# A change to a kernel

A Trainium2 kernel in raw Bass. Each change is traced through the code before it is run; then its result is given, and at the end why.

## The inputs

From the reference program:

~~~python
kernel_name = 'mk_flamingo_gated_d2_seqx_r4_41f237'
~~~

The reference program's inputs, by name, type and shape:

~~~text
x: float32 [2, 1024, 256]
ctx_1024: float32 [2, 77, 256]
fside_BxSxS2_0: float32 [2, 1024, 77]
g_xattn: float32 [2]
g_ffn: float32 [2]
L0_xattn_w_q: float32 [256, 256]
L0_xattn_w_k: float32 [256, 256]
L0_xattn_w_v: float32 [256, 256]
L0_xattn_w_o: float32 [256, 256]
L0_ffn_w1: float32 [1024, 256]
L0_ffn_w2: float32 [256, 1024]
L1_xattn_Wq: float32 [256, 256]
L1_xattn_bq: float32 [256]
L1_xattn_Wk: float32 [256, 256]
L1_xattn_bk: float32 [256]
L1_xattn_Wv: float32 [256, 256]
L1_xattn_bv: float32 [256]
L1_xattn_Wo: float32 [256, 256]
L1_xattn_bo: float32 [256]
L1_xattn_distance_scaling: float32 []
L1_ffn_router_w: float32 [8, 256]
L1_ffn_router_b: float32 [8]
L1_ffn_w1: float32 [8, 256, 1024]
L1_ffn_b1: float32 [8, 1024]
L1_ffn_w2: float32 [8, 1024, 256]
L1_ffn_b2: float32 [8, 256]
L1_ffn_gamma: float32 [256]
L1_ffn_beta: float32 [256]
~~~

## The kernel

This version passes the check below. Parts that the changes do not touch are left out, as marked.

~~~python
import numpy as np
from contextlib import ExitStack
import concourse.bass as bass
from concourse import mybir
F32, F16 = mybir.dt.float32, mybir.dt.float16
ALU = mybir.AluOpType
ACT = mybir.ActivationFunctionType
AX = mybir.AxisListType
B, S, D, H, KEYS, HID = 2, 1024, 256, 16, 77, 1024
HD = D // H
N = B * S
NT = N // 128
UR = 256
NU = N // UR
UPB = NU // B
DK = D // 128
FK = HID // 128
HH = H // 2
TPH = 5
KR = -(-HH * KEYS // TPH)
KC = KR * TPH
VW = HD + 1
VH0 = [t * KR // KEYS for t in range(TPH)]
VHN = [min(HH, ((t + 1) * KR - 1) // KEYS + 1) - VH0[t] for t in range(TPH)]
SLOTS = max(VHN)
GH = 4
QB = 2 * HD
QM = 3 * QB
# ... lines 29 to 35 stand in the diff
SK = 16.0
SSC = SY * SK / HD ** -0.5
SM = 1024.0
SV = 64.0
# ... lines 40 to 45 left out
def build(nc, io):
    es = ExitStack()
    with es:
        def sb(name, shape, dt=F32):
            return es.enter_context(nc.sbuf_tensor(name, shape, dt))
        def sem(name):
            return es.enter_context(nc.semaphore(name))
        id32 = sb("id32", [128, 128])
# ... lines 54 to 56 left out
        hmask = sb("hmask", [128, HH], F16)
        selb = sb("selb", [128, KC], F16)
        sel = selb[0:KEYS, :]
        pmask = sb("pmask", [128, 2])
# ... lines 61 to 63 left out
        wraw = {}
# ... lines 65 to 69 left out
        whl = {}
        for w in "qo":
            whl[1, w] = [sb(f"w{w}1_{p}", [128, DK, D], F16) for p in ("hi", "lo")]
        tw_raw = sb("tw_raw", [128, 2, DK * HID])
        tw1_raw = tw_raw[:, 0, :].rearrange("p (c n) -> p c n", c=DK)
        tw2_raw = tw_raw[:, 1, :].rearrange("p (c n) -> p c n", c=FK)
        ew1_raw = space[:, 0:2 * HID].rearrange("p (c n) -> p c n", c=DK)
        ew2_raw = space[:, 2 * HID:].rearrange("p (c n) -> p c n", c=FK)
# ... lines 78 to 83 stand in the diff
        orow = sb("orow", [128, 2, D])
        NSC = 5
        bc = sb("bc", [128, NSC + 2 * D])
# ... lines 87 to 93 left out
        bN = sb("bN", [128, NT, KEYS], F16)
        bb = sb("bb", [128, N], F16)
        bT = [bb[0:KEYS, :], sb("bT_lo", [KEYS, N], F16)]
        k32 = sb("k32", [128, DK, B * KEYS])
        ksp = [sb(f"ksp_{p}", [128, DK, B * KEYS], F16) for p in ("hi", "lo")]
# ... lines 99 to 107 stand in the diff
        xTf = sb("xTf", [128, NU, DK, UR])
        xTs = xTf[:, :, :, :].rearrange("p u c r -> p (u c r)").bitcast(F16).rearrange(
            "p (u a c r) -> p u a c r", u=NU, a=2, c=DK)
        q = [sb(f"q_{p}", [128, 2, DK, UR], F16) for p in ("hi", "lo")]
        mx = sb("mx", [128, 2, H + 128]);
        mT = sb("mT", [H, 2, UR], F16)
        p32b = sb("p32", [128, 4 * 2 * UR])
        p32 = p32b[0:KR, :].rearrange("p (n t r) -> p n t r", n=4, t=2)
        pp = [sb(f"pp_{p}", [128, 2 * 2 * TPH * UR], F16) for p in ("hi", "lo")]
# ... lines 117 to 130 left out
        ehT = [t[:, 0:2 * FK * UR].rearrange("p (a c r) -> p a c r", a=2, c=FK) for t in pp]
        y32, xgb = [hq1[:, i, :].rearrange("p (a j d) -> p a j d", a=2, j=2) for i in (0, 1)]
        def psum(name, banks):
            return es.enter_context(nc.psum_tensor(name, [128, banks, 512], F32))
        psD2, psBE, psA = psum("psD", 2), psum("psBE", 2), psum("psA", 4)
# ... lines 136 to 141 stand in the diff
            return (psD2, psBE)[n % 2][:, :, :].rearrange("p b c -> p (b c)")
        def hTps(j):
            return psA[:, j, :][:, :].bitcast(F16)[:, 0:FK * 128].rearrange("p (c r) -> p c r", c=FK)
# ... lines 145 to 152 left out
        d_x = [sem(f"d_x{u}") for u in range(NU)]
        d_ctx = sem("d_ctx"); d_row = sem("d_row"); d_col = sem("d_col")
        d_w = {k: sem(f"d_w{k[1]}{k[0]}") for k in wraw}
        d_tw1 = sem("d_tw1"); d_tw2 = sem("d_tw2"); d_ew1 = sem("d_ew1"); d_ew2 = sem("d_ew2")
        d_dist = sem("d_dist")
        d_out = [sem(f"d_out{i}") for i in (0, 1)]
# ... lines 159 to 168 stand in the diff
        n_dve, n_pool = [0], [0]
        s_var = sem("s_var"); s_rs = sem("s_rs")
        class Stage:
            def __init__(self, tag, names):
                self.s = {n: sem(f"{n}_{tag}") for n in names.split()}
            def __getitem__(self, n):
                return self.s[n]
        A = [Stage(f"a{l}", "pq pm pmT psc ppv poT pwo pxT qhi qlo mx mTc exp phi plo norm oTh oTl res fac app xn dq q1 xTh xTl")
             for l in (0, 1)]
# ... lines 178 to 184 stand in the diff
        def parts(u):
            return [xTs[:, u, i, :, :] for i in (0, 1)]
        block = es.enter_context(nc.Block())
        @block.sync
        def _(sp):
            def load_x(u):
                sp.dma_start(xs[:, 2 * u:2 * u + 2, :],
                             io["x"][u * UR:(u + 1) * UR, :].rearrange("(t p) d -> p t d", p=128)).then_inc(d_x[u], 16)
# ... lines 193 to 218 stand in the diff
                if l == 1 and u == 0:
                    sp.wait_ge(A[0]["psc"], 5 * NU)
                ge(sp, a["psc"], 5 * (u - NQ + 1))
                for p in (0, 2):
# ... lines 223 to 229 stand in the diff
            def shift_rows(l, u):
# ... lines 231 to 238 stand in the diff
            load_x(1)
            load_w(0, "qvo")
            for u in (2, 3):
                load_x(u)
            sp.dma_start(distN[:, :, :], io["distN"].rearrange("(t p) k -> p t k", p=128)).then_inc(d_dist, 16)
            sp.dma_start(distT[:, :], io["distT"]).then_inc(d_dist, 16)
# ... lines 245 to 257 stand in the diff
            sp.dma_start(tw2_raw[:, :, :], io["tw2"].rearrange("(c p) n -> p c n", p=128)).then_inc(d_tw2, 16)
            query_blocks(0, 1)
            shift_rows(0, 1)
            query_blocks(0, 2)
            load_w(1, "kv")
            shift_rows(0, 2)
            query_blocks(0, 3)
            load_w(1, "qo")
            shift_rows(0, 3)
            for u in range(4, NU):
                query_blocks(0, u)
# ... lines 269 to 275 stand in the diff
            sp.dma_start(ew2_raw[:, :, :], io["ew2"][0].rearrange("(c p) n -> p c n", p=128)).then_inc(d_ew2, 16)
            for u in range(NU):
                query_blocks(1, u)
                shift_rows(1, u)
            for u in range(NU):
                sp.wait_ge(E["out"], u + 1)
                sp.dma_start(io["out"][u * UR:(u + 1) * UR, :].rearrange("(t p) d -> p t d", p=128),
                             y32[:, u % 2, :, :]).then_inc(d_out[u % 2], 16)
            for i in (0, 1):
                sp.wait_ge(d_out[i], 16 * NU // 2)
        @block.gpsimd
        def _(pool):
            def link(i):
                n_pool[0] += 1
                i.then_inc(c_pool, 1)
                pool.wait_ge(c_pool, n_pool[0])
            def diag(t, v):
# ... lines 293 to 306 stand in the diff
            def factors(n, scale):
                rsqrt(n)
                g = lns[:, n % 4, :, :]
                pool.wait_ge(s_rs, n + 1)
                link(nc.gpsimd.tensor_tensor(g[:, 2, :], g[:, 1, :], g[:, 1, :], ALU.mult))
# ... lines 312 to 327 left out
            def normalise(n, out, u, scale):
                g = factors(n, scale)
                link(nc.gpsimd.tensor_tensor(out, xs[:, 2 * u:2 * u + 2, :],
                                             mv[:, n % 4, :, 0:1].to_broadcast([128, 2, D]), ALU.subtract))
                return nc.gpsimd.tensor_tensor(out, out, g[:, 5, :].unsqueeze(2).to_broadcast([128, 2, D]), ALU.mult)
            nc.gpsimd.memset(epsc[:, 1:2], 1e-9)
            nc.gpsimd.memset(epsc[:, 3:4], MAGIC)
            nc.gpsimd.memset(epsc[:, 4:5], MAGICQ)
# ... lines 336 to 359 stand in the diff
            link(nc.gpsimd.affine_select(out=selv, in_=selv, compare_op=ALU.not_equal, fill=SM, base=0,
                                         pattern=[[0, HH], [-1, KEYS]], channel_multiplier=1))
            nc.gpsimd.affine_select(out=selv[:, :, 0:BLO], in_=selv[:, :, 0:BLO], compare_op=ALU.not_equal, fill=SM,
                                    base=-KEYS, pattern=[[0, HH], [-1, BLO]], channel_multiplier=1)
# ... lines 364 to 370 stand in the diff
            for t in range(TPH):
                v = vm[:, t, :]
                at = KR * t - KEYS * VH0[t]
                link(nc.gpsimd.affine_select(out=v, in_=v, compare_op=ALU.is_ge, fill=0.0, base=at,
                                             pattern=[[-KEYS, SLOTS]], channel_multiplier=1))
                i = nc.gpsimd.affine_select(out=v, in_=v, compare_op=ALU.is_ge, fill=0.0, base=KEYS - 1 - at,
                                            pattern=[[KEYS, SLOTS]], channel_multiplier=-1)
                if t < TPH - 1:
                    link(i)
            i.then_inc(s_const, 1)
            diag(id16, 1.0)
            def plo(l, u, r):
# ... lines 383 to 388 left out
                nc.gpsimd.tensor_tensor(pl[:, u % 2, 2 * r:2 * r + 2, :], p32[:, n % 4, :, :],
                                        ph[:, u % 2, 2 * r:2 * r + 2, :], ALU.subtract).then_inc(a["plo"], 1)
# ... lines 391 to 396 left out
            for s in range(NU + 4):
# ... lines 398 to 402 left out
                if s == 3:
                    diag(idm, SM)
            pool.wait_ge(s_gsc, 3)
# ... lines 406 to 414 stand in the diff
                                        orow[:, 0:1, :].to_broadcast([128, 2, D]), ALU.add).then_inc(F["xb"], 1)
            pool.wait_ge(s_tw, 8)
            for s in range(NU + 4):
                attn_slot(1, s)
            for u in range(NU):
# ... lines 420 to 425 left out
                nc.gpsimd.tensor_tensor(xnk[:, 2 * u:2 * u + 2, :], xnk[:, 2 * u:2 * u + 2, :],
                                        orow[:, 1:2, :].to_broadcast([128, 2, D]), ALU.add).then_inc(E["xb"], 1)
                factors_dve(4 * NU + u, E["fac"])
        @block.scalar
        def _(act):
# ... lines 431 to 437 stand in the diff
                        i = a_(k32[:, c, :], src, ACT.Copy, scale=SK)
                    else:
                        i = a_(k32[:, c, :], src, ACT.Identity, scale=SK, bias=bks[:, c:c + 1])
                i.then_inc(s_k32, 1)
            def tables_v(l):
                act.wait_ge(s_vp, l + 1)
                ge(act, s_v, l)
                a_(v32[:, :, :], psA[0:KEYS, 1 - l, :].rearrange("p (b d) -> p b d", b=B), ACT.Copy,
                   scale=SV).then_inc(s_v32, 1)
            def xT_hi(stage, u, bank=psX):
                act.wait_ge(stage["pxT"], u + 1)
                a_(xTs[:, u, 0, :, :], bank[:, :].rearrange("p (c r) -> p c r", c=DK), ACT.Copy).then_inc(stage["xTh"], 1)
            def ln0_transposed(u):
                act.wait_ge(L0["pxT"], u + 1)
                a_(xTf[:, u, :, :].rearrange("p c r -> p (c r)"), (psG if u == 1 else lnb(u))[:, :],
# ... lines 453 to 478 stand in the diff
                for j in (0, 1):
# ... lines 480 to 486 stand in the diff
                if (s, r) in ((1, 4), (2, 4), (3, 1)):
                    ln0_transposed(2 * s + 1)
# ... lines 489 to 492 left out
                if s == 1 and r in (0, 2):
                    act.wait_ge(d_dist, 32)
                    t, b_ = ((distN, epsc[:, 1:2]), (distT, epsc[0:KEYS, 1:2]))[r // 2]
                    a_(t, t, ACT.Ln, bias=b_).then_inc(s_ln, 1)
                if s == 2 and r == 5:
                    act.wait_ge(d_row, 16 * 7)
                    a_(gate[:, :], bc[:, 0:4], ACT.Tanh).then_inc(s_gate, 1)
                if s in (2, 3) and r == 5:
                    k = s - 2
                    raw, w, d = ((tw1_raw, tw1, d_tw1), (tw2_raw, tw2, d_tw2))[k]
                    act.wait_ge(d, 16)
                    a_(w[:, :, :], raw[:, :, :], ACT.Abs, accum_out=wsum[:, k:k + 1]).then_inc(s_abs, 1)
                t = slice(r // 3 * NT // 2, (r // 3 + 1) * NT // 2)
                c = slice(r // 3 * N // 2, (r // 3 + 1) * N // 2)
                if s == 5 and r in (1, 4):
                    act.wait_ge(s_ln, 2)
                    act.wait_ge(s_gsc, 3)
                    a_(bN[:, t, :], distN[:, t, :], ACT.Copy, scale=dcol[:, 0:1])
                if s == 6 and r in (1, 4):
# ... lines 512 to 517 stand in the diff
                    act.wait_ge(d, 16)
                    act.wait_ge(F["pm1"], 2 * NU) if s == 3 else act.wait_ge(F["pm2"], NU)
                n = w[0].shape[1] // 2
                i = r // 3
                a_(w[0][:, i * n:(i + 1) * n, :], raw[:, i * n:(i + 1) * n, :], ACT.Copy, scale=SW).then_inc(s_sph, 1)
# ... lines 523 to 532 left out
            def outputs_hi(l, u):
# ... lines 534 to 536 left out
                a_((oTf[:, u % 2, :, :], oTs[:, u % 2, 0, :, :])[l], psX[:, :].rearrange("p (c r) -> p c r", c=DK),
                   ACT.Copy).then_inc(a["oTh"], 1)
# ... lines 539 to 658 left out
            def expert_hidden(u, steps=range(4)):
                e = E
                if u == 0:
                    act.wait_ge(s_spl, 6)
                act.wait_ge(A[1]["ppv"], min(2 * (NU - 1 + u), 2 * NU))
                ge(act, e["pm2"], u - 1)
                for r in steps:
# ... lines 666 to 668 left out
                    for i2 in (0, 1):
                        c = 2 * r + i2
                        i = a_(ehT[0][:, u % 2, c, :], eps_(n)[:, i2 * UR:(i2 + 1) * UR], ACT.Relu,
                               scale=1.0 / SW, bias=b1s[:, c:c + 1])
                        i = a_(eh32[:, n % 4, i2, :], eps_(n)[:, i2 * UR:(i2 + 1) * UR], ACT.Relu,
# ... lines 674 to 682 stand in the diff
                    ln0_transposed(2 * s + 2)
                if s == 2:
# ... lines 685 to 707 left out
        def _(dve):
            v = nc.vector
            def link(i):
                n_dve[0] += 1
                i.then_inc(c_dve, 1)
                dve.wait_ge(c_dve, n_dve[0])
# ... lines 714 to 729 left out
            def apply(n, out, src, r):
                for j in (0, 1):
                    i = v.tensor_scalar(out[:, j, :], src[:, j, :], mv[:, n % 4, j, 0:1], r[:, j:j + 1],
                                        ALU.subtract, ALU.mult)
                return i
            def xT_lo(stage, u, bank=psX):
                dve.wait_ge(stage["xTh"], u + 1)
                v.tensor_tensor(xTs[:, u, 1, :, :], bank[:, :].rearrange("p (c r) -> p c r", c=DK),
# ... lines 738 to 746 stand in the diff
                    dve.wait_ge(A[0]["pm"], 6 * NU)
                v.tensor_tensor(kt[:, c, b, 0:HH * KEYS].rearrange("p (h k) -> p h k", h=HH),
                                ksp[0][:, c:c + 1, b * KEYS:(b + 1) * KEYS].to_broadcast([128, HH, KEYS]),
                                hmask[:, :].unsqueeze(2).to_broadcast([128, HH, KEYS]), ALU.mult).then_inc(s_kt, 1)
            def tables_v(l, step):
                if step == 0:
                    dve.wait_ge(s_v32, l + 1)
                    ge(dve, s_vop, 4 * l)
                    link(v.tensor_copy(vsp[0][:, :, 0:D], v32[:, :, :]))
                    v.tensor_tensor(vsp[1][:, :, 0:D], v32[:, :, :], vsp[0][:, :, 0:D], ALU.subtract).then_inc(s_v, 1)
                    return
                b, hf = divmod(step - 1, 2)
                dve.wait_ge(s_vop, 4 * l + step)
# ... lines 760 to 763 left out
                i.then_inc(s_vo, 1)
                v.tensor_scalar(vo[:, b, hf, :, :, HD], vm[:, :, :], SM * SONE, None, ALU.mult).then_inc(s_vo, 1)
# ... lines 766 to 768 left out
            def ln0_apply(u, r):
                ge(dve, L0["pxT"], u - 1)
# ... lines 771 to 793 stand in the diff
                if (s, r) == (0, 1):
                    queries_lo(0, 0)
                if (s, r) == (0, 4):
                    key_rows()
            def small_columns(r):
                if r == 0:
                    dve.wait_ge(s_gate, 1)
                    dve.wait_ge(d_row, 16 * 7)
                    dve.wait_ge(d_col, 16 * 4)
# ... lines 803 to 821 left out
            def ternary_round(k, i):
                raw, w = [t[:, :, :].rearrange("p c n -> p (c n)")[:, i * 512:(i + 1) * 512]
# ... lines 824 to 826 left out
                v.scalar_tensor_tensor(w, raw, wrs[:, 0, k:k + 1], w, ALU.is_gt, ALU.subtract).then_inc(s_tw, 1)
# ... lines 828 to 832 left out
            def expert_weights_low(k, i):
                raw, w = ((ew1_raw, ew1), (ew2_raw, ew2))[k]
# ... lines 835 to 880 left out
            def divide(l, u):
# ... lines 882 to 886 left out
                v.tensor_tensor(o32[:, u % 2, :, :].rearrange("p j (h d) -> p j h d", h=H), banks[:, :, :, 0:HD],
                                rec[:, :, :].unsqueeze(3).to_broadcast([128, 2, H, HD]), ALU.mult).then_inc(a["norm"], 1)
            def attn_slot(l, s, ln):
                a = A[l]
                for r in range(6):
                    j, k = divmod(r, 3)
                    if s < NU:
                        n = 6 * s + r
                        hn = (6, 6, 4)[k]
# ... lines 896 to 903 stand in the diff
                    if r == (1 if s < NU else 0) and 0 <= s - 4 < NU:
                        residual_stats(l, s - 4, ln)
# ... lines 906 to 910 left out
                    if r == 3 and l == 1 and 0 <= u < NU:
                        dve.wait_ge(a["oTh"], u + 1)
                        v.tensor_tensor(oTs[:, u % 2, 1, :, :], psX[:, :].rearrange("p (c r) -> p c r", c=DK),
                                        oTs[:, u % 2, 0, :, :], ALU.subtract).then_inc(a["oTl"], 1)
# ... lines 915 to 922 left out
                    if l == 0 and s == 1 and 1 <= r < 5:
                        if r == 1:
                            dve.wait_ge(s_const, C_VM)
# ... lines 926 to 1044 left out
            for u in (NU - 2, NU - 1):
                expert_sum(u)
                expert_norm(u)
# ... lines 1048 to 1053 stand in the diff
                        i = tr(bank[:, c * UR + j * 128:c * UR + j * 128 + 128], src[:, j, c * 128:(c + 1) * 128], id32[:, :])
# ... lines 1055 to 1067 stand in the diff
                pe.wait_ge(d_w[l, "v"], 16)
                if l == 1:
                    pe.wait_ge(d_col, 16 * 4)
                    pe.wait_ge(A[0]["xTh"], NU - 4)
                    pe.wait_ge(s_k32, 2)
# ... lines 1073 to 1079 left out
                i.then_inc(s_vp, 1)
            def tables_vo(l, k):
                b, hf = divmod(k, 2)
                if k == 0:
                    pe.wait_ge(s_v, l + 1)
                else:
                    pe.wait_ge(s_vo, 8 * l + 2 * k - 1)
# ... lines 1087 to 1094 left out
                i.then_inc(s_vop, 1)
            def ln0_transposes(u):
# ... lines 1097 to 1099 left out
                if u == 3:
                    pe.wait_ge(s_v32, 1)
                x_transposes(xn[:, u % 2, :, :], L0["pxT"], lnb(u))
            tables_k(0)
            pe.wait_ge(s_const, C_ID)
            ln0_transposes(0)
            ln0_transposes(1)
            def scores(l, u, r):
# ... lines 1108 to 1110 left out
                if r == 0:
                    pe.wait_ge(d_q[u % NQ], QN[l] * (u // NQ + 1) + l * QN[0] * len(range(u % NQ, NU, NQ)))
                    if u == 0:
# ... lines 1114 to 1120 stand in the diff
                rows = QL if l == 0 else QL + KEYS - BLO
                for k in (0, 1):
                    hf, t = divmod(2 * r + k, TPH)
                    o = psD[n % 2][0:KR, k * UR:(k + 1) * UR]
                    first = k == 0
                    if l == 1:
# ... lines 1127 to 1133 stand in the diff
            def maxima(l, u, r):
                a, b = A[l], u // UPB
                j, k = divmod(r, 3)
                n = 6 * u + r
                if r == 0:
                    pe.wait_ge(a["qhi"], u + 1)
                    if u == 0:
                        pe.wait_ge(s_kt, 4 * l + 2)
                    if u == UPB:
                        pe.wait_ge(s_kt, 4 * l + 4)
# ... lines 1144 to 1146 left out
                hn = (6, 6, 4)[k]
                first = True
                if l == 1:
# ... lines 1150 to 1158 stand in the diff
                a, b = A[l], u // UPB
                if not 0 <= u < NU:
                    return
                if j == 0:
                    if u == 0:
                        pe.wait_ge(s_vo, 8 * l + 8)
# ... lines 1165 to 1170 left out
                for hf in (0, 1):
                    for t in range(TPH):
                        h0, hn = hf * HH + VH0[t], VHN[t]
# ... lines 1174 to 1183 left out
            def project(l, u):
# ... lines 1185 to 1188 left out
                for j in (0, 1):
                    o = psX[:, j * D:(j + 1) * D]
                    rows_ = slice(j * 128, (j + 1) * 128)
                    first = j == 0
                    for c in range(DK):
                        if l == 0:
                            i = mm(o, oTf[:, u % 2, c, rows_], wraw[0, "o"][:, c, :], start=first,
                                   stop=(j == 1 and c == DK - 1))
                            first = False
                            continue
                        for x_, w_ in ((0, 0), (0, 1), (1, 0)):
                            i = mm(o, oTs[:, u % 2, x_, c, rows_], whl[1, "o"][w_][:, c, :], start=first,
                                   stop=(j == 1 and c == DK - 1 and x_ == 1))
                            first = False
                i.then_inc(a["pwo"], 1)
            def queries(l, u):
# ... lines 1205 to 1211 left out
                    ge(pe, a["xTl"], u - 5)
                xh, xl = parts(u)
# ... lines 1214 to 1220 stand in the diff
                        for x_, w_ in ((xh, 0), (xl, 0), (xh, 1)):
                            i = mm(psQ[:, c * UR:(c + 1) * UR], w[w_][:, k, c * 128:(c + 1) * 128], x_[:, k, :],
                                   start=(c == 0 and k == 0 and x_ is xh and w_ == 0), stop=(c == k == DK - 1 and w_ == 1))
                i.then_inc(a["pq"], 1)
            def input_transposed(l, u):
# ... lines 1226 to 1234 left out
                if l == 0 and u == NU - 5:
                    pe.wait_ge(s_k32, 2)
# ... lines 1237 to 1272 left out
            def attn_slot(l, s):
                a = A[l]
                for r in range(6):
# ... lines 1276 to 1300 left out
                    if l == 0 and s == 4 and r == 0:
# ... lines 1302 to 1304 left out
                        mm(psQ[:, 0:2], ones32[:, :], wsum[:, :], start=True, stop=True).then_inc(s_wsp, 1)
                    if r == 4 and 0 <= s - 3 < NU:
                        if s == 3 and l == 0:
                            pe.wait_ge(d_w[0, "o"], 16)
# ... lines 1309 to 1316 left out
                    ln0_transposes(2 * s + 2)
            def before(l, u):
# ... lines 1319 to 1325 stand in the diff
                    if l == 1:
                        pe.wait_ge(s_const, C_IDM)
# ... lines 1328 to 1346 left out
            def ternary_transposed(u):
                f = F
                if u == 0:
                    pe.wait_ge(s_v32, 2)
# ... lines 1351 to 1456 left out
def kernel(**inputs):
# ... lines 1458 to 1478 left out
    io = {k: nc.dram_tensor(f"in_{k}", v.shape, mybir.dt.from_np(v.dtype), kind="ExternalInput").ap()
          for k, v in arrays.items()}
    io["out"] = nc.dram_tensor("out_0", (N, D), F32, kind="ExternalOutput").ap()
# ... lines 1482 to 1484 left out
~~~

## The check

Each version is built for the chip and then run in the instruction-level simulator with its race detector on. The run must end, and the outputs must be finite and agree with the reference within bounds. A version can fail by a data race, a semaphore race, a deadlock, NaN or inf, wrong values, a read of memory that it has not written, or a refusal by the build. The simulator fills memory that was never written with NaN and refuses most reads of bytes that still belong to an earlier tile.

## Change 1, to the kernel above

~~~diff
--- before.py
+++ after.py
@@ -29,7 +29,10 @@
 QL = QM + 2
 BLO = 128 - KEYS
 NQ = 3
-QN = (16 * (3 * GH + 2), 16 * (3 * GH + 3))
+QN = (16 * 5, 16 * 6)
+KW = 2 * KR
+KS = 2 * KEYS - KR
+MP = ((0, 5, 2), (5, 8, 1), (1, 4, 2))
 SX = 16.0
 SW = 16.0
 SY = SX * SW
@@ -78,6 +81,7 @@
         ew1 = [sb(f"ew1_{p}", [128, DK, HID], F16) for p in ("hi", "lo")]
         ew2 = [sb(f"ew2_{p}", [128, FK, D], F16) for p in ("hi", "lo")]
         tw1, tw2 = ew1[0], ew2[0]
+        wqp, wkp = [ew1[1][:, i, :].bitcast(F32).rearrange("p (k n) -> p k n", k=DK) for i in (0, 1)]
         bq_c = sb("bq_c", [128, DK]); bk_c = sb("bk_c", [128, DK]); b1_c = sb("b1_c", [128, FK])
         bqs = sb("bqs", [128, DK]); bks = sb("bks", [128, DK]); b1s = sb("b1s", [128, FK])
         bv_r = sb("bv_r", [1, D])
@@ -99,9 +103,10 @@
         v32 = sb("v32", [KEYS, B, D])
         vsp = [sb(f"vsp_{p}", [KEYS, B, D + HD], F16) for p in ("hi", "lo")]
         kt = sb("kt_hi", [128, DK, B, KC], F16)
-        kml = sb("km_lo", [128, DK, B, 2 * KEYS], F16)
-        ktb = sb("ktb", [128, DK * B, GH, 2 * KR], F16)
-        qb = sb("qb", [128, NQ, DK, GH, UR], F16)
+        km = sb("km", [128, 2, DK * B, KW], F16)
+        ktb = sb("ktb", [128, GH, DK * B, KW], F16)
+        ktbf = ktb[:, :, :, :].rearrange("p g n w -> p (g n w)")
+        qb = sb("qb", [128, NQ, GH, DK, UR], F16)
         vo = sb("vo", [KR, B, 2, TPH, SLOTS, VW], F16)
         vlo = sb("vlo", [KR, B, 2, TPH, SLOTS, HD], F16)
         wsum = sb("wsum", [128, 2]); ws = sb("ws", [128, 2]); wrs = sb("wrs", [128, 2, 2])
@@ -136,6 +141,10 @@
         psD = [psD2[:, i, :] for i in range(2)]
         psQ, psV, psX = psA[:, 0, :], psA[:, 1:3, :], psA[:, 3, :]
         psG = psA[:, 2, :]
+        def spread(w):
+            return w[:, :, :].rearrange("p k (c g r) -> p (k c) r g", c=DK, g=GH)
+        def spreaded(w):
+            return w[:, :, :].rearrange("p k (c r g) -> p (k c) r g", c=DK, g=GH)
         def low16(t):
             return t.bitcast(F16).rearrange("p (n two) -> p n two", two=2)[:, :, 0]
         def hps(n):
@@ -159,10 +168,10 @@
         s_const = sem("s_const")
         s_gate = sem("s_gate"); s_gsc = sem("s_gsc")
         s_abs = sem("s_abs"); s_wsp = sem("s_wsp"); s_ws = sem("s_ws"); s_tw = sem("s_tw");
-        s_spl = sem("s_spl")
+        s_spl = sem("s_spl"); s_wkp = sem("s_wkp"); s_wqp = sem("s_wqp")
         s_sph = sem("s_sph")
-        s_kp = sem("s_kp"); s_ks = sem("s_ks"); s_k32 = sem("s_k32"); s_v32 = sem("s_v32"); s_vp = sem("s_vp"); s_v = sem("s_v")
-        s_vop = sem("s_vop"); s_vo = sem("s_vo"); s_kt = sem("s_kt"); s_ktl = sem("s_ktl")
+        s_kp = sem("s_kp"); s_km = sem("s_km"); s_k32 = sem("s_k32"); s_v32 = sem("s_v32"); s_vp = sem("s_vp"); s_v = sem("s_v")
+        s_vop = sem("s_vop"); s_vo = sem("s_vo"); s_kt = sem("s_kt")
         d_ktb = sem("d_ktb"); d_bb = sem("d_bb"); d_q = [sem(f"d_q{i}") for i in range(NQ)]
         s_ln = sem("s_ln"); s_bt = sem("s_bt"); s_bm = sem("s_bm"); s_bias = sem("s_bias")
         c_dve = sem("c_dve"); c_pool = sem("c_pool")
@@ -178,7 +187,7 @@
         F = Stage("f0", "pm1 phT pm2 pxT gelu amax q1 hTc res xn xb xTh xTl")
         E = Stage("f1", "pm1 pm2 relu hlo y fac xgb xb out")
         L0 = Stage("l0", "fac xn pxT xT")
-        C_ONES, C_ID, C_HMASK, C_KTB, C_SEL, C_VM, C_ID16, C_IDM = range(1, 9)
+        C_ONES, C_ID, C_KTB, C_SEL, C_VM, C_ID16, C_IDM = range(1, 8)
         def ge(eng, s, n):
             if n > 0:
                 eng.wait_ge(s, n)
@@ -193,26 +202,16 @@
             def load_w(l, ws_):
                 for w in ws_:
                     sp.dma_start(wraw[l, w][:, :, :], io[f"w{w}{l}"].rearrange("(c p) n -> p c n", p=128)).then_inc(d_w[l, w], 16)
-            def key_blocks():
-                sp.wait_ge(A[0]["psc"], 5 * NU)
-                sp.wait_ge(s_kt, 8)
-                for g in range(GH):
-                    rows = slice(g * QB, (g + 1) * QB)
-                    cols = slice(g * 2 * KEYS, (g + 1) * 2 * KEYS)
-                    at = slice(g * (2 * KEYS - KR), g * (2 * KEYS - KR) + 2 * KEYS)
-                    for p in (0, 1):
-                        sp.dma_start(ktb[p * QB:(p + 1) * QB, :, g, at],
-                                     kt[rows, :, :, cols].rearrange("p c b k -> p (c b) k")).then_inc(d_ktb, 16)
-                sp.wait_ge(s_ktl, 2)
-                for g in range(GH):
-                    rows = slice(g * QB, (g + 1) * QB)
-                    at = slice(g * (2 * KEYS - KR), g * (2 * KEYS - KR) + 2 * KEYS)
-                    sp.dma_start(ktb[2 * QB:QM, :, g, at],
-                                 kml[rows, :, :, :].rearrange("p c b k -> p (c b) k")).then_inc(d_ktb, 16)
+            def key_blocks(l):
+                sp.wait_ge(s_km, l + 1)
+                if l == 0:
+                    sp.wait_ge(s_bm, 1)
+                else:
+                    sp.wait_ge(A[0]["psc"], 5 * NU)
+                for p, t in ((0, 0), (1, 0), (2, 1)):
+                    sp.dma_start(ktb[p * QB:(p + 1) * QB, :, :, :], km[:, t, :, :]).then_inc(d_ktb, 16)
             def head_pairs(l, u, p, t):
-                for g in range(GH):
-                    sp.dma_start(qb[p * QB:(p + 1) * QB, u % NQ, :, g, :],
-                                 t[g * QB:(g + 1) * QB, u % 2, :, :]).then_inc(d_q[u % NQ], 16)
+                sp.dma_start(qb[p * QB:(p + 1) * QB, u % NQ, :, :, :], t[:, u % 2, :, :]).then_inc(d_q[u % NQ], 16)
             def query_blocks(l, u):
                 a, i = A[l], u % NQ
                 sp.wait_ge(a["qhi"], u + 1)
@@ -223,7 +222,7 @@
                     head_pairs(l, u, p, q[0])
                 if l == 1:
                     v = bT[1][BLO:KEYS, u * UR:(u + 1) * UR]
-                    sp.dma_start(qb[QL:QL + KEYS - BLO, i, :, :, :].rearrange("p c g r -> p (c g) r"),
+                    sp.dma_start(qb[QL:QL + KEYS - BLO, i, :, :, :].rearrange("p g c r -> p (g c) r"),
                                  v.unsqueeze(1).to_broadcast([KEYS - BLO, GH * DK, UR])).then_inc(d_q[i], 16)
                 sp.wait_ge(a["qlo"], u + 1)
                 head_pairs(l, u, 1, q[1])
@@ -231,8 +230,8 @@
                 a, i = A[l], u % NQ
                 sp.wait_ge(a["mTc"], u + 1)
                 for r in (0, 1):
-                    sp.dma_start(qb[QM + r:QM + r + 1, i, :, :, :].rearrange("p c g r -> p (c g) r"),
-                                 mT[r:H:2, u % 2, :]).then_inc(d_q[i], 16)
+                    sp.dma_start(qb[QM + r:QM + r + 1, i, :, :, :].rearrange("p g c r -> p (g c) r"),
+                                 mT[r * HH:(r + 1) * HH, u % 2, :]).then_inc(d_q[i], 16)
             sp.dma_start(ctxT[:, :, :], io["ctxT"].rearrange("(c p) k -> p c k", p=128)).then_inc(d_ctx, 16)
             load_x(0)
             load_w(0, "k")
@@ -245,13 +244,16 @@
             for u in (4, 5):
                 load_x(u)
             sp.dma_start(tw1_raw[:, :, :], io["tw1"].rearrange("(c p) n -> p c n", p=128)).then_inc(d_tw1, 16)
+            key_blocks(0)
             for o, name in ((bc[:, 0:2], "g_xattn"), (bc[:, 2:4], "g_ffn"), (bc[:, 4:5], "dscale"),
                             (bc[:, NSC:NSC + D], "gamma"), (bc[:, NSC + D:], "beta"), (orow[:, 0, :], "bo"),
                             (orow[:, 1, :], "b2")):
                 sp.dma_start(o, io[name].to_broadcast([128, o.shape[1]])).then_inc(d_row, 16)
-            for o, name in ((bq_c, "bq"), (bk_c, "bk"), (b1_c, "b1"), (bv_r, "bv")):
+            query_blocks(0, 0)
+            for o, name in ((bq_c, "bq"), (bk_c, "bk")):
+                sp.dma_start(o[:, :], io[name].rearrange("(g r) c -> r g c", g=GH)).then_inc(d_col, 16)
+            for o, name in ((b1_c, "b1"), (bv_r, "bv")):
                 sp.dma_start(o[:, :], io[name]).then_inc(d_col, 16)
-            query_blocks(0, 0)
             shift_rows(0, 0)
             for u in (6, 7):
                 load_x(u)
@@ -269,7 +271,7 @@
                 shift_rows(0, u)
             sp.wait_ge(s_bias, 2)
             sp.dma_start(bb[KEYS:128, :], bT[1][0:BLO, :]).then_inc(d_bb, 16)
-            key_blocks()
+            key_blocks(1)
             sp.wait_ge(F["phT"], 2 * NU)
             sp.wait_ge(F["amax"], NU)
             sp.dma_start(ew1_raw[:, :, :], io["ew1"][0].rearrange("(c p) n -> p c n", p=128)).then_inc(d_ew1, 16)
@@ -293,14 +295,6 @@
                 link(nc.gpsimd.memset(t[:, :], 0.0))
                 nc.gpsimd.affine_select(out=t[:, :], in_=t[:, :], compare_op=ALU.not_equal, fill=v, base=0,
                                         pattern=[[-1, 128]], channel_multiplier=1).then_inc(s_const, 1)
-            def keys_low(l):
-                pool.wait_ge(s_ks, l + 1)
-                ge(pool, d_ktb, 12 * 16 * l)
-                for r in (0, 1):
-                    i = nc.gpsimd.tensor_scalar(
-                        kml[:, :, :, r * KEYS:(r + 1) * KEYS].rearrange("p c b k -> p (c b) k"),
-                        ksp[1][:, :, :].rearrange("p c (b k) -> p (c b) k", b=B), pmask[:, r:r + 1], None, ALU.mult)
-                i.then_inc(s_ktl, 1)
             def rsqrt(n):
                 pool.wait_ge(s_var, n + 1)
                 nc.gpsimd.tensor_tensor(lns[:, n % 4, 1, :], lns[:, n % 4, 0, :], mhalf[:, :], ALU.pow).then_inc(s_rs, 1)
@@ -336,24 +330,19 @@
             nc.gpsimd.memset(epsc[:, 5:6], -Q0)
             nc.gpsimd.memset(epsc[:, 6:7], -SHIFT * SSC / SM)
             nc.gpsimd.memset(mx[:, :, :], 0.0)
+            nc.gpsimd.memset(km[:, :, :, :].rearrange("p a n w -> p (a n w)").bitcast(F32), 0.0)
             link(nc.gpsimd.memset(mhalf[:, :], -0.5))
             nc.gpsimd.memset(ones32[:, :], 1.0).then_inc(s_const, 1)
             diag(id32, 1.0)
-            link(nc.gpsimd.memset(hmask[:, :], 1.0))
-            link(nc.gpsimd.affine_select(out=hmask[:, :], in_=hmask[:, :], compare_op=ALU.is_ge, fill=0.0, base=0,
-                                         pattern=[[-HD, HH]], channel_multiplier=1))
-            nc.gpsimd.affine_select(out=hmask[:, :], in_=hmask[:, :], compare_op=ALU.is_ge, fill=0.0, base=HD - 1,
-                                    pattern=[[HD, HH]], channel_multiplier=-1).then_inc(s_const, 1)
             rsqrt(0)
             rsqrt(1)
             pool.wait_ge(s_bm, 1)
             for g in range(GH):
-                at = g * (2 * KEYS - KR)
-                v = ktb[:, 0, g, at:at + 2 * KEYS].rearrange("p (h k) -> p h k", h=2)
-                link(nc.gpsimd.affine_select(out=v, in_=v, compare_op=ALU.not_equal, fill=-SM, base=-QM,
+                v = ktb[QM:, g, 0, 0:2 * KEYS].rearrange("p (h k) -> p h k", h=2)
+                link(nc.gpsimd.affine_select(out=v, in_=v, compare_op=ALU.not_equal, fill=-SM, base=0,
                                              pattern=[[-1, 2], [0, KEYS]], channel_multiplier=1))
                 i = nc.gpsimd.affine_select(out=v[:, :, BLO:], in_=v[:, :, BLO:], compare_op=ALU.not_equal, fill=SM,
-                                            base=-QL, pattern=[[0, 2], [-1, KEYS - BLO]], channel_multiplier=1)
+                                            base=QM - QL, pattern=[[0, 2], [-1, KEYS - BLO]], channel_multiplier=1)
             i.then_inc(s_const, 1)
             link(nc.gpsimd.memset(selb[:, :], 0.0))
             selv = selb[:, 0:HH * KEYS].rearrange("p (h k) -> p h k", h=HH)
@@ -364,7 +353,6 @@
             nc.gpsimd.memset(kt[:, :, :, HH * KEYS:KC], 0.0)
             nc.gpsimd.memset(vsp[0][:, :, D:D + HD], 0.0)
             nc.gpsimd.memset(vsp[1][:, :, D:D + HD], 0.0).then_inc(s_const, 1)
-            keys_low(0)
             for u in (2, 3):
                 factors_act(u, SX, L0["fac"])
             link(nc.gpsimd.memset(vm[:, :, :], 1.0 / SM))
@@ -406,9 +394,6 @@
             for u in range(NU):
                 if u == 0:
                     pool.wait_ge(A[0]["pxT"], NU)
-                if u == 3:
-                    pool.wait_ge(A[0]["psc"], 5 * NU)
-                    keys_low(1)
                 ge(pool, F["pxT"], u - 1)
                 normalise(2 * NU + u, xn[:, u % 2, :, :], u, SX).then_inc(F["xn"], 1)
                 nc.gpsimd.tensor_tensor(xs[:, 2 * u:2 * u + 2, :], xs[:, 2 * u:2 * u + 2, :],
@@ -431,7 +416,7 @@
             a_ = nc.scalar.activation
             def tables_k(l):
                 act.wait_ge(s_kp, l + 1)
-                ge(act, s_ks, l)
+                ge(act, s_km, l)
                 for c in range(DK):
                     src = psQ[:, c * 256:c * 256 + B * KEYS]
                     if l == 0:
@@ -453,26 +438,17 @@
                    ACT.Copy).then_inc(L0["xT"], 1)
             act.wait_ge(s_const, C_ONES)
             a_(epsc[:, 0:1], epsc[:, 1:2], ACT.Copy)
-            def key_blocks():
-                act.wait_ge(s_const, C_KTB)
-                act.wait_ge(s_kt, 4)
-                for g in range(GH):
-                    rows = slice(g * QB, (g + 1) * QB)
-                    cols = slice(g * 2 * KEYS, (g + 1) * 2 * KEYS)
-                    at = slice(g * (2 * KEYS - KR), g * (2 * KEYS - KR) + 2 * KEYS)
-                    for p in (0, 1):
-                        act.dma_start(ktb[p * QB:(p + 1) * QB, :, g, at],
-                                      kt[rows, :, :, cols].rearrange("p c b k -> p (c b) k")).then_inc(d_ktb, 16)
-            def key_blocks_low():
-                act.wait_ge(s_ktl, 1)
-                for g in range(GH):
-                    rows = slice(g * QB, (g + 1) * QB)
-                    at = slice(g * (2 * KEYS - KR), g * (2 * KEYS - KR) + 2 * KEYS)
-                    act.dma_start(ktb[2 * QB:QM, :, g, at],
-                                  kml[rows, :, :, :].rearrange("p c b k -> p (c b) k")).then_inc(d_ktb, 16)
             def weights_hi(l, w):
                 act.wait_ge(d_w[l, w], 16)
-                a_(whl[l, w][0][:, :, :], wraw[l, w][:, :, :], ACT.Copy, scale=SW).then_inc(s_sph, 1)
+                hi, raw = whl[l, w][0], wraw[l, w]
+                if w == "q":
+                    a_(spreaded(hi), spread(raw), ACT.Copy, scale=SW).then_inc(s_sph, 1)
+                else:
+                    a_(hi[:, :, :], raw[:, :, :], ACT.Copy, scale=SW).then_inc(s_sph, 1)
+            def keys_spread(l):
+                act.wait_ge(d_w[l, "k"], 16)
+                ge(act, s_kp, l)
+                a_(spreaded(wkp), spread(wraw[l, "k"]), ACT.Copy).then_inc(s_wkp, 1)
             def ln0_applied(u):
                 act.wait_ge(L0["fac"], u - 1)
                 ge(act, L0["pxT"], u - 1)
@@ -480,7 +456,10 @@
                     i = a_(xn[:, u % 2, j, :], xs[:, 2 * u + j, :], ACT.Identity, scale=lns[:, u % 4, 5, j:j + 1],
                            bias=lns[:, u % 4, 7, j:j + 1])
                 i.then_inc(L0["xn"], 1)
+            keys_spread(0)
             tables_k(0)
+            act.wait_ge(d_w[0, "q"], 16)
+            a_(spreaded(wqp), spread(wraw[0, "q"]), ACT.Copy).then_inc(s_wqp, 1)
             ln0_transposed(0)
             ln0_transposed(1)
             def setup(s, r):
@@ -512,6 +491,8 @@
                     a_(bT[0][:, c], distT[:, c], ACT.Copy, scale=dcol[0:KEYS, 0:1]).then_inc(s_bt, 1)
                 if s in (4, 5) and r == 3:
                     weights_hi(1, "qo"[s - 4])
+                if s == 6 and r == 3:
+                    keys_spread(1)
             def expert_weights(s, r):
                 raw, w, d = ((ew1_raw, ew1, d_ew1), (ew2_raw, ew2, d_ew2))[s - 3]
                 if r == 1:
@@ -674,9 +655,7 @@
                                scale=1.0 / SW, bias=b1s[:, c:c + 1])
                     i.then_inc(e["relu"], 1)
             queries_hi(0, 0)
-            key_blocks()
             tables_v(0)
-            key_blocks_low()
             for s in range(NU + 1):
                 attn_slot(0, s)
                 if s < 3:
@@ -738,9 +717,15 @@
                                 xTs[:, u, 0, :, :], ALU.subtract).then_inc(stage["xTl"], 1)
             def split_keys(l):
                 dve.wait_ge(s_k32, l + 1)
-                ge(dve, s_ktl, l)
                 link(v.tensor_copy(ksp[0][:, :, :], k32[:, :, :]))
-                v.tensor_tensor(ksp[1][:, :, :], k32[:, :, :], ksp[0][:, :, :], ALU.subtract).then_inc(s_ks, 1)
+                link(v.tensor_tensor(ksp[1][:, :, :], k32[:, :, :], ksp[0][:, :, :], ALU.subtract))
+                ge(dve, d_ktb, 3 * 16 * l)
+                for p in (0, 1):
+                    for r in (0, 1):
+                        i = v.tensor_scalar(km[:, p, :, r * KEYS:(r + 1) * KEYS],
+                                            ksp[p][:, :, :].rearrange("p c (b k) -> p (c b) k", b=B), pmask[:, r:r + 1],
+                                            None, ALU.mult)
+                i.then_inc(s_km, 1)
             def keys_high(l, i):
                 b, c = divmod(i, DK)
                 if l == 1 and i == 0:
@@ -771,23 +756,28 @@
                 apply(u, xn[:, u % 2, :, :], xs[:, 2 * u:2 * u + 2, :], r).then_inc(L0["xn"], 1)
             def split_low(k, raw, hl):
                 dve.wait_ge(s_sph, k)
-                v.scalar_tensor_tensor(hl[1][:, :, :], raw[:, :, :], SW, hl[0][:, :, :],
-                                       ALU.mult, ALU.subtract).then_inc(s_spl, 1)
+                if k == 1:
+                    for n in range(DK * DK):
+                        i = v.scalar_tensor_tensor(spreaded(hl[1])[:, n], spread(raw)[:, n], SW, spreaded(hl[0])[:, n],
+                                                   ALU.mult, ALU.subtract)
+                else:
+                    i = v.scalar_tensor_tensor(hl[1][:, :, :], raw[:, :, :], SW, hl[0][:, :, :], ALU.mult, ALU.subtract)
+                i.then_inc(s_spl, 1)
             v.memset(ktb[:, :, :, :].rearrange("p n g k -> p (n g k)").bitcast(F32), 0.0).then_inc(s_bm, 1)
             ln0_stats(0)
             ln0_stats(1)
             ln0_apply(0, refine(0, SX))
-            dve.wait_ge(s_const, C_HMASK)
-            v.tensor_reduce(pmask[:, :], hmask[:, :].rearrange("p (g r) -> p r g", r=2), AX.X, ALU.max)
+            dve.wait_ge(s_const, C_ID)
+            link(v.tensor_reduce(hmask[:, :].rearrange("p (g e) -> p g e", e=2),
+                                 id32[:, :].rearrange("p (e r g) -> p g e r", e=2, g=GH), AX.X, ALU.max))
+            link(v.tensor_reduce(pmask[:, :], hmask[:, :].rearrange("p (g r) -> p r g", r=2), AX.X, ALU.max))
             split_keys(0)
             ln0_apply(1, refine(1, SX))
             for i in range(4):
                 keys_high(0, i)
             def key_rows():
                 dve.wait_ge(s_const, C_KTB)
-                v.tensor_copy(ktb[QM:, 1:, :, :].rearrange("p n g k -> p n (g k)"),
-                              ktb[QM:, 0:1, :, :].rearrange("p n g k -> p n (g k)").to_broadcast(
-                                  [128 - QM, DK * B - 1, GH * 2 * KR])).then_inc(s_bm, 1)
+                v.tensor_copy(ktb[QM:, :, 1:, :], ktb[QM:, :, 0:1, :].to_broadcast([128 - QM, GH, DK * B - 1, KW])).then_inc(s_bm, 1)
             def ln0_steps(s, r):
                 if (s, r) in ((0, 2), (0, 3), (0, 5), (1, 1), (1, 5), (2, 1)):
                     ln0_stats({(0, 2): 2, (0, 3): 3, (0, 5): 4, (1, 1): 5, (1, 5): 6, (2, 1): 7}[s, r])
@@ -896,8 +886,9 @@
                         dve.wait_ge(a["pm"], n + 1)
                         if r == 0:
                             ge(dve, a["pmT"], s - 1)
-                        v.tensor_reduce(mx[:, s % 2, j * H + 6 * k:j * H + 6 * k + hn],
-                                        psBE[:, n % 2, 0:hn * KEYS].rearrange("p (h k) -> p h k", h=hn),
+                        pairs = mx[:, s % 2, j * H:(j + 1) * H].rearrange("p (e q) -> p q e", e=2)
+                        v.tensor_reduce(pairs[:, MP[k][0]:MP[k][1]:MP[k][2], :],
+                                        psBE[:, n % 2, 0:hn * KEYS].rearrange("p (q e k) -> p q e k", e=2, k=KEYS),
                                         AX.X, ALU.max).then_inc(a["mx"], 1)
                     if r == 0 and 0 <= s - 3 < NU:
                         divide(l, s - 3)
@@ -1048,6 +1039,8 @@
         @block.tensor
         def _(pe):
             mm, tr = nc.tensor.matmul, nc.tensor.transpose
+            def block(g, n, t):
+                return (g * DK * B + n) * KW - g * KS + (t - g) * KR
             def x_transposes(src, done, bank=psX):
                 for j in (0, 1):
                     for c in range(DK):
@@ -1055,13 +1048,13 @@
                 i.then_inc(done, 1)
             def tables_k(l):
                 pe.wait_ge(d_ctx, 16)
-                pe.wait_ge(d_w[l, "k"], 16)
+                pe.wait_ge(s_wkp, l + 1)
                 if l == 1:
                     pe.wait_ge(A[0]["qlo"], NU)
                     pe.wait_ge(A[0]["xTh"], NU - 5)
                 for c in range(DK):
                     for k in range(DK):
-                        i = mm(psQ[:, c * 256:c * 256 + B * KEYS], wraw[l, "k"][:, k, c * 128:(c + 1) * 128],
+                        i = mm(psQ[:, c * 256:c * 256 + B * KEYS], wkp[:, k, c * 128:(c + 1) * 128],
                                ctxT[:, k, :], start=(c == 0 and k == 0), stop=(c == k == DK - 1))
                 i.then_inc(s_kp, 1)
             def tables_v(l):
@@ -1114,7 +1107,7 @@
                         if l == 1:
                             pe.wait_ge(F["gelu"], 2 * NU)
                             pe.wait_ge(d_bb, 16)
-                        pe.wait_ge(d_ktb, 12 * 16 * (l + 1))
+                        pe.wait_ge(d_ktb, 3 * 16 * (l + 1))
                         pe.wait_ge(s_bm, 2)
                 n = 5 * u + r
                 ge(pe, a["exp"], n - 1)
@@ -1127,7 +1120,7 @@
                         mm(o, selb[:, t * KR:(t + 1) * KR], bb[:, u * UR:(u + 1) * UR], start=first, stop=False)
                         first = False
                     for g in range(max(t - 1, 0), min(t + 1, GH)):
-                        i = mm(o, ktb[0:rows, hf * B + b, g, (t - g) * KR:(t - g + 1) * KR], qb[0:rows, u % NQ, hf, g, :],
+                        i = mm(o, ktbf[0:rows, block(g, hf * B + b, t):block(g, hf * B + b, t) + KR], qb[0:rows, u % NQ, g, hf, :],
                                start=first, stop=(k == 1 and g == min(t + 1, GH) - 1))
                         first = False
                 i.then_inc(a["psc"], 1)
@@ -1150,9 +1143,9 @@
                     mm(psBE[:, n % 2, 0:hn * KEYS], idm[:, :],
                        bN[:, 2 * u + j:2 * u + j + 1, :].to_broadcast([128, hn, KEYS]), start=True, stop=False)
                     first = False
-                for hf, c0, c1, o0 in (((0, 0, 6, 0),), ((0, 6, 8, 0), (1, 0, 4, 2)), ((1, 4, 8, 0),))[k]:
+                for hf, c0, c1, o0 in (((0, 0, 6, 0),), ((1, 4, 6, 0), (0, 6, 8, 2), (1, 6, 8, 4)), ((1, 0, 4, 0),))[k]:
                     i = mm(psBE[:, n % 2, o0 * KEYS:(o0 + c1 - c0) * KEYS], q[0][:, u % 2, hf, j * 128:(j + 1) * 128],
-                           kt[:, hf, b, c0 * KEYS:c1 * KEYS], start=first, stop=(k != 1 or hf == 1))
+                           kt[:, hf, b, c0 * KEYS:c1 * KEYS], start=first, stop=(k != 1 or c0 + hf == 7))
                     first = False
                 i.then_inc(a["pm"], 1)
             def values(l, u, j):
@@ -1214,7 +1207,7 @@
                 for c in range(DK):
                     for k in range(DK):
                         if l == 0:
-                            i = mm(psQ[:, c * UR:(c + 1) * UR], wraw[0, "q"][:, k, c * 128:(c + 1) * 128], xTf[:, u, k, :],
+                            i = mm(psQ[:, c * UR:(c + 1) * UR], wqp[:, k, c * 128:(c + 1) * 128], xTf[:, u, k, :],
                                    start=(c == 0 and k == 0), stop=(c == k == DK - 1))
                             continue
                         w = whl[1, "q"]
@@ -1319,7 +1312,7 @@
                 pe.wait_ge((L0["xT"], F["xTl"])[l], u + 1)
                 if u == 0:
                     if l == 0:
-                        pe.wait_ge(d_w[0, "q"], 16)
+                        pe.wait_ge(s_wqp, 1)
                         pe.wait_ge(s_k32, 1)
                     if l == 1:
                         pe.wait_ge(s_spl, 2)
~~~

### Trace

1. Hunks in order.
- Constants: `QN` = (80, 96), `KW` = 248, `KS` = 30, `MP`. KR = 124, KC = 620, QM = 96, QL = 98, BLO = 51.
- `wqp`, `wkp` are fp32 views of `ew1[1]`, under the same bytes as the low expert weights.
- `km` replaces `kml`; `ktb` and `qb` put g first; `ktbf` is the flat view.
- `spread`/`spreaded`: column g*32+r moves to r*4+g.
- Semaphores `s_wkp`, `s_wqp`, `s_km` are new; `s_ks`, `s_ktl`, `C_HMASK` go.
- SP: `key_blocks(l)` has 3 DMAs, `head_pairs` 1; `mT` rows change; `key_blocks(0)` and `query_blocks(0, 0)` move; `bq`, `bk` loads are permuted.
- Pool: `keys_low` and the `hmask` build go; `km` memset; selects on `ktb[QM:]`.
- ACT: key DMAs go; `keys_spread`, the `wqp` copy, spread `weights_hi`.
- DVE: `split_keys` fills `km`; `split_low`; `hmask` from `id32`; `key_rows`; `pairs`.
- PE: `block`, new waits, new maxima pieces, `wqp`/`wkp` operands.

2. Counts. Per unit `d_q` gets 2 + 1 `head_pairs` and 2 `shift_rows` = 5 DMAs, plus the `bT[1]` DMA for l = 1 = 6: `QN` agrees. `d_ktb` gets 3 per layer: PE waits 48, 96; DVE waits 48. Pool increments of `s_const`: ones 1, `id32` 2, ktb 3, sel 4, vm 5, id16 6, idm 7, matching `range(1, 8)`. `d_col` still has four DMAs for the wait on 64.

3. Reshaping DMAs. `km[:, t]` is 128 × 4 × 248; the destination is 32 × 4 × 4 × 248, the same count. In element order source partition r*4+g lands at row r, block g. After the spread, partition r*4+g holds original column g*32+r, so block g is head pair g, row r its dimension. `qb` follows the same map: 128 × 2 × 256 into 32 × 4 × 2 × 256. Both sides take partitions from dim 0 only. The Trainium skill, DMA: Bandwidth & Descriptors, derives the engine count from both slowest dims, here 16. The `bq` load maps DRAM row g*32+r to partition r*4+g, consistent.

4. Masks. `id32` viewed `(e r g)` gives column e*64+r*4+g; so `hmask[p, 2g+e]` = 1 for g = p%4, e = p//64. Partition p has original r = p//4, head parity r//16 = p//64. Correct. `pmask[p, r]` reduces over g: parity. Both reduces are linked, and `link` follows before `split_keys` uses `pmask` as a pointer scalar.

5. `block`. Old layout had keys of pair g at offset 30g. Tile t, pair g needs start (t−g)*124 − 30g from the block start, which is the formula. g = 0: t = 0 reads 0..124, t = 1 reads 124..248 (154.. are zeros). g = 3, t = 3: −90..34, reading the previous block's 158..248. g = 3, t = 4: 34..158. g = 1, t = 1: −30, reading 218..248 of the previous block. All spill lies in 154..248, zero by the `km` memset for rows 0..95 and by the `ktb` memset for rows 96+, since the selects cover 0..154 only. Smallest index is 0; largest (15)*248−90+124+124 = 3878 < 3968.

6. Shift rows. Head hf*8+2g+e has parity e and pair q = 4hf+g. The `qb` row QM+r is ordered (g c), position s = 2g+hf, read from `mT[r*8+s]`. `pairs[q', e]` is `mx` column e*8+q', so q' must be 2g+hf. k = 0: hf 0, g 0..2 → 0, 2, 4 = `0:5:2`. k = 1: (hf1,g2), (hf0,g3), (hf1,g3) → 5, 6, 7 = `5:8:1`. k = 2: hf1, g 0, 1 → 1, 3 = `1:4:2`. All 16 columns are written. For k = 1 the three matmuls write disjoint columns 0..154, 154..308, 308..462 of one bank, in layer 0 with `start` only on the first, `stop` at `c0 + hf == 7`, the last piece.

7. `km` writers. Pool memsets `km`, then increments `s_const` on the later `ones32` memset; DVE waits `C_ID` before `split_keys(0)`. The memset sits before `link(memset mhalf)`, which waits on Pool. The Trainium skill, GPSIMD Engine Reference, has each core start the next instruction only when it has finished its share of the one before, and gives completion over all eight cores, so the later increment covers it. For l = 1, `ge(dve, d_ktb, 48)` orders the rewrite after the first reads. `ksp[1]` is now read only on DVE, after a `link`.

8. `ktb`. DMA rows 0..95 wait `s_bm` ≥ 1 (DVE memset) and `s_km`. The Pool selects touch rows 96..127 only, start partition 96; base 0 gives p − h, fill at rows 96+h; base −2 gives row 98+k', as before if the channel index counts from the operand's start. `key_rows` copies n = 0 to n = 1..3 after `C_KTB`; PE waits `s_bm` ≥ 2. SP's wait on `s_bm` ≥ 1: the second increment comes from the same engine later. Layer 1 waits `psc` ≥ 40.

9. `k32` reuse. ACT waits `s_km` ≥ l before rewriting `k32`; that increment follows the linked reads. Closed by `ge(act, s_km, l)`.

10. `wkp`/`wqp` against `ew1[1]`. `keys_spread(1)` waits `s_kp` ≥ 1 and `d_w[1,"k"]`. Does `ew1[1]` get written while PE still reads? `expert_weights_low` reads `ew1_raw`, loaded after `F["phT"]` ≥ 16, after `key_blocks(1)` on SP, which waits `s_km` ≥ 2, hence `s_k32` ≥ 2, hence `s_kp` ≥ 2: the last `wkp` read is done. The last `wqp` read precedes `psc` ≥ 40, also waited there. The link from `d_ew1` to the DVE write goes through `act.wait_ge(d, 16)` and lines left out.

11. Deadlock on SP's new order. `key_blocks(0)` waits `s_km` 1, needing `d_ctx`, `d_w[0,"k"]`, `d_x[0]`, `d_x[1]`, all issued earlier; ACT runs `keys_spread(0)` after `C_ONES`, PE `tables_k(0)` first. `query_blocks(0, 0)` waits `qhi`, `qlo` of layer 0, needing `s_wqp` and `d_w[0,"q"]`, issued earlier, and now precedes the `d_col` loads. The printed `d_col` waits are in `small_columns` and `tables_v(1)`; `queries_lo(0, 0)` runs at (0, 1). `small_columns` waits `s_gate`, given at s = 2, which already followed `shift_rows(0, 0)`. No cycle shows. `keys_spread(1)` at s = 6, r = 3: PE `tables_k(1)` waits `qlo` ≥ 8 and now `s_wkp` ≥ 2; its call site is left out. At (6, 3) ACT's `keys_spread(1)` itself waits `d_w[1,"k"]` and `s_kp` ≥ 1.

12. Removed waits. ACT's `s_kt` ≥ 4 and `C_KTB` guarded only the removed DMAs. The second `pmask` link is new and closes a same-engine read. `split_low` with k = 1 waits `s_sph` ≥ 1, the q copy at s = 4; four 3-D operations write disjoint slices, increment on the last. Space: `km` 3968 B replaces 1232 B, small growth.

13. Weighing. Indices, masks and counts all agree, and no printed line gives a certain fault. The riskiest new access is the spill read through `ktbf` and the alias on `ew1[1]`, closed by the `km` memset and by `sp.wait_ge(s_km, l + 1)`. The remaining risks are a build refusal of the reshaping DMAs or an ordering in unprinted lines. The forecast is a pass.

Verdict before the run: it passes the check (chance of passing: 62 in 100).

### Result

The version failed with a data race.

~~~text
RaceCondition: Serialization hazard (Pool instruction with Q7 core 6 reading SBUF partitions 96-111 then Pool instruction with Q7 core 0 reading SBUF partitions 96-111): the earlier instruction is Pool instruction #18 and engine Pool is only synchronized with Pool instructions through #14 when the current instruction issues; two Q7 cores both reading, or both writing, the same 16 SBUF partitions at the same time can corrupt data and hang the Pool engine (seen on trn2 hardware). Make the Pool engine wait for the earlier instruction's completion before it issues the current one.
Earlier instruction:
I-285 :  PL TensorTensor wait:S[s_var]>=2 out=[dt.float32@lns_set+18:[[64, 128], [1, 2]]] in=[dt.float32@lns_set+16:[[64, 128], [1, 2]], dt.float32@mhalf_set:[[2, 128], [1, 2]]] op=AluOpType.pow  update:S[s_rs]++1
Current instruction:
I-287 :  PL TensorScalarAffineSelect out=[dt.float16@ktb_set+380928:[[3968, 32], [1, 154]]] in=[R[Pool_val_-998244352_288], dt.float16@ktb_set+380928:[[3968, 32], [1, 154]]] base=0 pattern=[[-1, 2], [0, 77]] channel_multiplier=1 compare_op=AluOpType.not_equal fill_value=nan  update:S[c_pool]++1
~~~

## Trying a fix

The message pairs `rsqrt(1)`, Pool #18, with the first select on `ktb[QM:]`. The `pow` covers 128 partitions, so core 6 reads 96-111. The change's line `v = ktb[QM:, g, 0, 0:2 * KEYS]...` starts at 96, and cores count from there, so core 0 reads 96-111. The last `link`, on the `id32` memset, precedes both `rsqrt` calls; `pool.wait_ge(s_bm, 1)` only orders DVE. Pool must wait for `s_rs` to reach 2. The same slip follows: the last select writes 96-111 with core 0, then the `selb` memset writes them with core 6, with no wait between; `s_const` at `C_KTB` supplies it. Restoring a 128-partition select would instead touch rows 0..95, which `key_blocks(0)` may be filling after `s_bm` 1.

~~~diff
--- before.py
+++ after.py
@@ -337,4 +337,5 @@
             rsqrt(0)
             rsqrt(1)
+            pool.wait_ge(s_rs, 2)
             pool.wait_ge(s_bm, 1)
             for g in range(GH):
@@ -345,4 +346,5 @@
                                             base=QM - QL, pattern=[[0, 2], [-1, KEYS - BLO]], channel_multiplier=1)
             i.then_inc(s_const, 1)
+            pool.wait_ge(s_const, C_KTB)
             link(nc.gpsimd.memset(selb[:, :], 0.0))
             selv = selb[:, 0:HH * KEYS].rearrange("p (h k) -> p h k", h=HH)
~~~

Both `rsqrt` increments precede the first new wait, and three `s_const` increments (ones, `id32`, `ktb`) precede the second, so neither can deadlock. Later increments come from Pool after each wait. The two waits close the passage into and out of the operands that start at 96; between selects the cores match. The remaining risk is a fault hidden so far: the reshaping DMAs, the alias on `ew1[1]`, or an ordering in left-out lines. A pass is more likely than not. Chance of passing: 77 in 100.

The patched version passed the check.

The pass bears out the cause: with both waits the check finds no race; the patched version was not run on a chip. The patch cures the fault, since Pool's completed work now separates core 6 from core 0 on 96-111. It keeps the whole change and gives up only the overlap of Pool instructions at the two waits. The wait on `C_KTB` was not run alone, so its need rests on the code.

## Why change 1 failed

The deciding rule comes from the message: two Q7 cores must not both read, or both write, the same 16 partitions without a wait on Pool's completion, and the reads clash even when the tensors differ. The Trainium skill, GPSIMD Engine Reference, says that consecutive Pool instructions are no barrier between cores.

Before the change the selects started at partition 0, so each core kept its own partitions in its own queue order although `rsqrt(1)` was equally unwaited. The message reports harm on trn2.

The trace in hindsight. Step 8 reached the place: "The Pool selects touch rows 96..127 only, start partition 96". It tested the bases and the overlap with the DMA rows, then moved on. It never asked which Q7 cores the new start partition gives those rows to, and it never looked at the selects' neighbours on Pool.

The diff prints them: `rsqrt(1)` without `link` before the selects, and the `selb` memset after the last one, which only increments `s_const`.

Step 7 relied on each core's queue order but left aside the same page's warning about order between cores. That warning could have raised the question; the read-against-read rule is the message's.

Step 13's "no printed line gives a certain fault" is therefore false. Its list of remaining risks, a build refusal or an ordering in unprinted lines, is false too: the race lies between two printed Pool instructions. Its choice of "the riskiest new access" is false as well: the access that failed was the first select on `ktb[QM:]`. The patched version passed with the reshaping DMAs, the spill read and the `ew1[1]` alias unchanged. The counts in steps 1, 2, 5 and 12 (80, 96, 48, 3878 < 3968, 3968 B against 1232 B) recount correctly.

To carry over. When a change moves the start partition of an operand of a Pool compute instruction, find which core now serves each 16 partitions. Check that a wait on Pool's own completion or an explicit drain of Pool separates it from every earlier and every later Pool instruction in which another core also reads partitions that it reads, or also writes partitions that it writes, in any tensor. A read of bytes that another core wrote needs such a wait or drain too. A wait on another engine's semaphore does not by itself give that.
